# A change to a kernel

A Trainium2 kernel in raw Bass. Each change is traced through the code before it is run; then its result is given, and at the end why.

## The inputs

The reference program's inputs, by name, type and shape:

~~~text
x: float32 [8, 1024, 128]
adj: int32 [1024, 1024]
L0_gnn_Wq: float32 [128, 128]
L0_gnn_bq: float32 [128]
L0_gnn_Wk: float32 [128, 128]
L0_gnn_bk: float32 [128]
L0_gnn_Wv: float32 [128, 128]
L0_gnn_bv: float32 [128]
L0_gnn_Wo: float32 [128, 128]
L0_gnn_bo: float32 [128]
L0_gnn_gamma: float32 [128]
L0_gnn_beta: float32 [128]
L0_ffn_gate_w: float32 [128, 8]
L0_ffn_gate_b: float32 [8]
L0_ffn_W1: float32 [8, 128, 256]
L0_ffn_b1: float32 [8, 256]
L0_ffn_W2: float32 [8, 256, 128]
L0_ffn_b2: float32 [8, 128]
~~~

## The kernel

This version passes the check below. Parts that the changes do not touch are left out, as marked.

~~~python
from contextlib import ExitStack
import concourse.bass as bass
from concourse import mybir
ALU = mybir.AluOpType
ACT = mybir.ActivationFunctionType
AX = mybir.AxisListType
F32 = mybir.dt.float32
F16 = mybir.dt.float16
BF16 = mybir.dt.bfloat16
I32 = mybir.dt.int32
U32 = mybir.dt.uint32
P = 128
WSCALE = 256.0
EPS = 1e-5
LIMIT = 10.0
RSQRT_MAGIC = float(0x5F3759DF - 0x400000)
NEWTON = 3
STAT_STEPS = 7 + 3 * NEWTON
def gnn_moe(nc, x, adj, Wq, bq, Wk, bk, Wv, bv, Wo, bo, gamma, beta, gate_w, gate_b, W1, b1, W2, b2, out):
    NB, N, D = x.shape
    T = N // P
    HEADS, DH = 4, 32
    E, _, HID = W1.shape
    KH = HID // P
    HALF = N // 2
    TH = T // 2
    STEPS = 2 * T
    STACKS = 8
    GROUP = 4
    GROUPS = STEPS // GROUP
    RING = 2 * GROUP
    LAG = GROUP + 3
    assert D == P and HEADS * DH == D and N == 1024 and HALF == 512 and KH == 2 and E == 8
    QSCALE = float(DH) ** -0.5
    ctx = ExitStack()
    with ctx:
        def sb(name, shape, dt):
            return ctx.enter_context(nc.sbuf_tensor(name, shape, dt))
        def sem(name):
            return ctx.enter_context(nc.semaphore(name))
# ... lines 41 to 84 left out
        ctxT = sb("ctxT", [P, HALF], F32)
        vec_raw = ctxT[0:E * KH + 3, 0:P]
        res = sb("res", [P, TH, P], F32)
        wqkvo_raw = res
        stats = sb("stats", [P, 4 * T, 6], F32)
        mean, shift, msq, var_e, rstd = [
            sb(name, [P, NB * T], F32) for name in ("mean", "shift", "msq", "var_e", "rstd")]
        shift2 = sb("shift2", [P, TH], F32)
        stats2 = sb("stats2", [P, TH, 6], F32)
        mean2 = sb("mean2", [P, TH], F32)
        msq2 = sb("msq2", [P, TH], F32)
        var_e2 = sb("var_e2", [P, TH], F32)
        rstd2 = sb("rstd2", [P, TH], F32)
        hid = ctx_sb[:, :, :].rearrange("p (r k) n -> p r k n", k=KH)
        acc = clip_buf[:, 0:2 * HALF].rearrange("p (r t d) -> p r t d", r=2, t=TH)
        hid_hi = prob_buf[:, 0:2 * KH * HALF].bitcast(F16).rearrange("p (r k n) -> p r k n", r=4, k=KH)
        hid_lo = prob_buf[:, 2 * KH * HALF:4 * KH * HALF].bitcast(F16).rearrange("p (r k n) -> p r k n", r=4, k=KH)
        def from_limit(first, *dims):
            size = 1
            for d in dims:
                size *= d
            flat = limit[:, :, :].rearrange("p t n -> p (t n)").bitcast(F32)[:, first:first + size]
            return flat.rearrange("p (a b) -> p a b", b=dims[-1]) if len(dims) == 2 else flat
        TILES = NB * T
        SPANS = (slice(0, TILES - T), slice(TILES - T, TILES))
# ... lines 110 to 123 left out
        score_ps = ctx.enter_context(nc.psum_tensor("score_ps", [P, 4, HALF], F32))
        sum_ps = ctx.enter_context(nc.psum_tensor("sum_ps", [P, 2, HALF], F32))
        side_ps = ctx.enter_context(nc.psum_tensor("side_ps", [P, 2, HALF], F32))
        den_ps = side_ps[:, 1, 0:HALF // 2]
        logits_ps = score_ps[:, 0, :].rearrange("p (c n) -> p c n", n=TH * E)
        qk_dram = nc.dram_tensor("qk_dram", (4, P, N), F16, kind="Internal").ap()
        den_dram = nc.dram_tensor("den_dram", (2, P, HALF // 2), F32, kind="Internal").ap()
        def side(i):
            return side_ps[:, i, :]
        def side_tiles(i):
            return side_ps[:, i, :].rearrange("p (t d) -> p t d", t=TH)
# ... lines 135 to 150 left out
        shift2_ready = sem("shift2_ready")
# ... lines 152 to 170 left out
        ctx_copied = sem("ctx_copied")
        rinv_ready = sem("rinv_ready")
        rinv_stored = sem("rinv_stored")
        rspread_loaded = [sem(f"rspread_loaded{j}") for j in range(GROUP)]
        scaled_ready = sem("scaled_ready")
        chunk_added = sem("chunk_added")
        ctxT_ready = sem("ctxT_ready")
        wo_done = sem("wo_done")
        res_ready = sem("res_ready")
        norm2_step = sem("norm2_step")
        y_ready = sem("y_ready")
        y_scaled = sem("y_scaled")
        x1_ready = sem("x1_ready")
        b_norm_step = sem("b_norm_step")
        b_shift_ready = sem("b_shift_ready")
        xn2_even_ready = sem("xn2_even_ready")
        xn2_odd_ready = sem("xn2_odd_ready")
        x2T_done = sem("x2T_done")
        x2T_hi_ready = sem("x2T_hi_ready")
# ... lines 190 to 206 left out
        LAST = NB - 1
        CONSTS = 3 + E + 2 * GROUP + 2
        CHUNKS = 2 * NB
        MIDDLE = NB // 2
        GATE_OPS = 11
        BATCHES = (range(0, 1), range(1, NB - 4), range(NB - 4, NB))
        def wait(eng, s, value):
            if not isinstance(value, int) or value > 0:
                eng.wait_ge(s, value)
        def bodies(eng, body):
            body(0)
            with eng.Fori(0, (NB - 2) // 2) as i:
                body(2 * i + 1, 1)
                body(2 * i + 2, 0)
            body(LAST)
        out_v = out.rearrange("b (c t p) d -> b c p t d", c=2, t=TH)
        def from_all(v, b, t):
            return v.rearrange("p (b t) -> p b t", t=T)[:, b, t:t + 1]
        def x1_tiles(b):
            return x1[:, b, :].rearrange("p (t d) -> p t d", t=T)
        block = ctx.enter_context(nc.Block())
        @block.sync
        def _(sp):
            def load_x(i):
                first, end = BATCHES[i].start, BATCHES[i].stop
                sp.dma_start(x1[:, first:end, :].rearrange("p b (t d) -> p (b t) d", d=D),
                             x[first:end].rearrange("b (t p) d -> p (b t) d", p=P)).then_inc(x_loaded[i], 16)
# ... lines 234 to 253 left out
            def spread(b, i, steps=range(GROUP)):
                G = GROUPS * b + i
                if steps[0] == 0:
                    sp.wait_ge(rinv_ready, G + 1)
                    wait(sp, chunk_added, GROUP * G - GROUP + 1)
                    sp.dma_start(den_dram[i % 2], rinv[:]).then_inc(rinv_stored, 16)
                    sp.wait_ge(rinv_stored, 16 * G + 16)
                rows = den_dram[i % 2].rearrange("(h c j) q -> c j h q", h=HEADS, c=2)
                for j in steps:
                    if j:
                        wait(sp, chunk_added, GROUP * G - GROUP + j + 1)
                    for c in range(2):
                        sp.dma_start(rspread[:, j, c * (HALF // 2):(c + 1) * (HALF // 2)],
                                     rows[c, j].rearrange("h (o q) -> h o q", o=1).to_broadcast([HEADS, DH, HALF // 2])
                                     ).then_inc(rspread_loaded[j], 16)
            def body(b, par=None):
                par = b % 2 if par is None else par
                first, last = isinstance(b, int) and b == 0, isinstance(b, int) and b == LAST
                if not first:
                    spread(b - 1, GROUPS - 1)
                spread(b, 0)
                if first:
                    sp.wait_ge(ffn_step, 6)
                    load_x(2)
                spread(b, 1)
                spread(b, 2)
            bodies(sp, body)
            spread(LAST, GROUPS - 1)
            def store(b, half):
                sp.wait_ge(acc_done, E * (2 * b + half + 1))
                sp.dma_start(out_v[b, half], acc[:, half, :, :]).then_inc(stored[half], 16)
            with sp.Fori(0, NB) as b:
                store(b, 0)
                store(b, 1)
            sp.wait_ge(stored[0], 16 * NB)
            sp.wait_ge(stored[1], 16 * NB)
        @block.gpsimd
        def _(pool):
            pool.memset(ident[:], 0.0).then_inc(consts_ready, 1)
            pool.memset(identb[:], 0.0).then_inc(consts_ready, 1)
            pool.memset(gather[:], 0.0).then_inc(consts_ready, 1)
            pool.memset(mean2[:], 0.0).then_inc(x1_ready, 1)
            for e in range(E):
                pool.memset(expert_no[:, e:e + 1], float(e)).then_inc(consts_ready, 1)
            pool.wait_ge(consts_ready, 3)
            for c in range(2):
                for j in range(GROUP):
                    pool.memset(gather[:, c, j, (DH // 2) * c + j:(DH // 2) * (c + 1):GROUP], 1.0).then_inc(consts_ready, 1)
            for m in (ident, identb):
                pool.affine_select(out=m[:], in_=m[:], compare_op=ALU.not_equal, fill=1.0, base=0,
                                   pattern=[[-1, P]], channel_multiplier=1).then_inc(consts_ready, 1)
            def prep_low(bb, i):
                pool.wait_ge(qk_hi_ready, 4 * bb + i + 1)
                pool.tensor_tensor(qk_lo[:, i, :], qk[:, i, :], qk_hi[:, i, :], ALU.subtract).then_inc(qk_lo_ready, 1)
            def add_beta(bb):
                pool.wait_ge(xn_ready, 2 * bb + 2)
                pool.tensor_tensor(x1_tiles(bb), x1_tiles(bb), rows_bc[:, 2:3, :].to_broadcast([P, T, P]),
                                   ALU.add).then_inc(x_beta_ready, 1)
            def prep_xn_bo(bb, par):
                wait(pool, res_ready, 2 * (bb - 1))
                pool.tensor_tensor(xn_bo[:, par, :, :], xn[:], rows_bc[:, 0:1, :].to_broadcast([P, T, P]),
                                   ALU.add).then_inc(xn_bo_ready, 1)
            def normalise(b, s):
                g, k, half = STEPS * b + s, s % T, s // T
                n = 2 * b + half
                pool.wait_ge(ctx_copied, g + 1)
                pool.wait_ge(rspread_loaded[s % GROUP], 32 * (GROUPS * b + s // GROUP + 1))
                fresh, by = ctx_sb[:, s % RING, :], rspread[:, s % GROUP, :]
                if k == 0:
                    wait(pool, ctxT_ready, n)
                    pool.tensor_tensor(ctx_acc[:], fresh, by, ALU.mult).then_inc(chunk_added, 1)
                else:
                    pool.wait_ge(chunk_added, g)
                    pool.tensor_tensor(fresh, fresh, by, ALU.mult).then_inc(scaled_ready, 1)
                    pool.wait_ge(scaled_ready, (T - 1) * n + k)
                    pool.tensor_tensor(ctx_acc[:], ctx_acc[:], fresh, ALU.add).then_inc(chunk_added, 1)
            def post_final(b, half):
                n = 2 * b + half
                pool.wait_ge(x_beta_ready, b + 1)
                pool.wait_ge(y_ready, n + 1)
                pool.tensor_tensor(res[:], res[:], rows_bc[:, 1:2, :].to_broadcast([P, TH, P]),
                                   ALU.mult).then_inc(y_scaled, 1)
                pool.wait_ge(y_scaled, n + 1)
                x1_half = x1[:, b, half * HALF:half * HALF + HALF].rearrange("p (t d) -> p t d", t=TH)
                pool.tensor_tensor(x1_half, res[:], x1_half, ALU.add).then_inc(x1_ready, 1)
            for i in range(4):
                prep_low(0, i)
            pool.wait_ge(rows_loaded, 16 * 6)
            add_beta(0)
            prep_xn_bo(0, 0)
            pool.tensor_scalar(gate_raw[:], gate_raw[:], WSCALE, 1.0, ALU.mult, ALU.mult).then_inc(gate_step, 1)
            pool.wait_ge(gate_step, 1)
            pool.tensor_scalar(gate_hi[:], gate_raw[:], 1.0, 1.0, ALU.mult, ALU.mult).then_inc(gate_step, 1)
            pool.wait_ge(gate_step, 2)
            pool.tensor_tensor(gate_lo[:], gate_raw[:], gate_hi[:], ALU.subtract).then_inc(gate_step, 1)
            def split_ffn(n, hi, lo):
                pool.wait_ge(ffn_w_loaded, 16 * 2)
                pool.tensor_scalar(w_raw[n], w_raw[n], WSCALE, 1.0, ALU.mult, ALU.mult).then_inc(ffn_step, 1)
                pool.wait_ge(ffn_step, 3 * n + 1)
                pool.tensor_scalar(hi, w_raw[n], 1.0, 1.0, ALU.mult, ALU.mult).then_inc(ffn_step, 1)
                pool.wait_ge(ffn_step, 3 * n + 2)
                pool.tensor_tensor(lo, w_raw[n], hi, ALU.subtract).then_inc(ffn_step, 1)
            def body(b, par=None):
                par = b % 2 if par is None else par
                first, last = isinstance(b, int) and b == 0, isinstance(b, int) and b == LAST
                for s in range(STEPS):
                    if s in LOW_AT and not last:
                        prep_low(b + 1, LOW_AT.index(s))
                    if s == 9 and not first:
                        post_final(b - 1, 0)
                    if s >= LAG:
                        normalise(b, s - LAG)
                    elif not first:
                        normalise(b - 1, s - LAG + STEPS)
                    if s == 15 and not first:
                        post_final(b - 1, 1)
                    if s == 6 and not last:
                        add_beta(b + 1)
                    if s == 14 and not last:
                        prep_xn_bo(b + 1, 1 - par)
                    if s == 0 and first:
                        split_ffn(0, w1_hi[:, :, :].rearrange("p e h -> p (e h)"),
                                  w1_lo[:, :, :].rearrange("p e h -> p (e h)"))
                    if s == 4 and first:
                        split_ffn(1, w2_hi[:, :, :, :].rearrange("p e k d -> p (e k d)"),
                                  w2_lo[:, :, :, :].rearrange("p e k d -> p (e k d)"))
            LOW_AT = (7, 8, 9, 10)
            bodies(pool, body)
            for s in range(STEPS - LAG, STEPS):
                if s == STEPS - LAG + 2:
                    post_final(LAST, 0)
                normalise(LAST, s)
            post_final(LAST, 1)
            def hid_low(c, u):
                for k in range(KH):
                    pool.wait_ge(hid_hi_ready, 2 * (E * c + u) + k + 1)
                    pool.tensor_tensor(hid_lo[:, u % 4, k, :], hid[:, u % 4, k, :], hid_hi[:, u % 4, k, :],
                                       ALU.subtract).then_inc(hid_lo_ready, 1)
            def body_b(b, par=None):
                for half in range(2):
                    for u in range(E):
                        hid_low(2 * b + half, u)
            bodies(pool, body_b)
        @block.scalar
        def _(act):
# ... lines 399 to 405 left out
            def prep_xn(bb, c):
                if isinstance(bb, int) and bb < 2:
                    act.wait_ge(shift_ready, bb + 1)
                else:
                    act.wait_ge(shift_ready, 3)
                wait(act, xn_bo_ready, bb)
                for t in range(c * TH, c * TH + TH):
                    ins = act.activation(xn[:, t, :], x1_tiles(bb)[:, t, :], ACT.Identity,
                                         bias=from_all(shift[:, :], bb, t), scale=from_all(rstd[:, :], bb, t))
                ins.then_inc(xn_ready, 1)
            def post_y(n):
                act.wait_ge(shift2_ready, n + 1)
                for t in range(TH):
                    ins = act.activation(res[:, t, :], res[:, t, :], ACT.Identity,
                                         bias=shift2[:, t:t + 1], scale=rstd2[:, t:t + 1])
                ins.then_inc(y_ready, 1)
            def xT_high(bb, c, bank=0):
                act.wait_ge(xT_done, 2 * bb + c + 1)
                act.activation(xT_hi[:, c, :], side(bank), ACT.Copy).then_inc(xT_hi_ready, 1)
            def qk_bias(bb, i, bank=0):
                act.wait_ge(qk_proj_done, 4 * bb + i + 1)
                act.activation(qk[:, i, :], side(bank), ACT.Identity,
                               bias=bq_scaled[:] if i < 2 else vec[:, E * KH + 1:E * KH + 2],
                               scale=(QSCALE if i < 2 else 1.0) / WSCALE).then_inc(qk_ready, 1)
            def store_parts(bb, i):
                for part, (ready, src) in enumerate(((qk_hi_ready, qk_hi), (qk_lo_ready, qk_lo))):
                    act.wait_ge(ready, 4 * bb + 2 * i + 2)
                    act.dma_start(qk_dram[2 * i + part].rearrange("p (c n) -> p c n", c=2),
                                  src[:, 2 * i:2 * i + 2, :]).then_inc(parts_stored, 16)
            def stack_parts(bb, par, i):
                both = isinstance(bb, int) and bb == 0
                act.wait_ge(parts_stored, 64 * bb + (64 if both else 32 * i + 32))
                dst, order = ((qstack, (0, 0, 1, 1)), (kstack, (0, 1, 0, 1)))[i]
                for r, part in enumerate(order):
                    if r == 0:
                        wait(act, qk_done, 2 * STEPS * (bb - 1))
                    act.dma_start(dst[DH * r:DH * r + DH, par, :, :],
                                  qk_dram[2 * i + part].rearrange("(h d) n -> d h n", h=HEADS)).then_inc(stacked, 16)
            def v_copy(bb, par, c, bank=0):
                act.wait_ge(v_proj_done, 2 * bb + c + 1)
                act.activation(v_sb[:, par, c * TH:c * TH + TH, :], side_tiles(bank), ACT.Copy,
                               scale=1.0 / WSCALE).then_inc(v_ready, 1)
            def ctx_copy(b, s):
                g = STEPS * b + s
                act.wait_ge(ctx_done, g + 1)
                wait(act, chunk_added, g - RING + 1)
                act.activation(ctx_sb[:, s % RING, :], sum_ps[:, s % 2, :], ACT.Copy).then_inc(ctx_copied, 1)
            def ctxT_out(n):
                act.wait_ge(chunk_added, T * (n + 1))
                wait(act, wo_done, n)
                act.activation(ctxT[:], ctx_acc[:], ACT.Identity, bias=bv_total[:]).then_inc(ctxT_ready, 1)
            act.wait_ge(w_split, 5)
# ... lines 458 to 473 left out
            def exp(b, s):
                for u in range(2):
                    act.wait_ge(clip_done, 2 * STEPS * b + 2 * s + u + 1)
                    wait(act, ctx_done, STEPS * b + s - 1)
                    wait(act, den_added, STEPS * b + s - 1)
                    act.activation(probs[:, s % 2, 2 * u:2 * u + 2, :], clipped[:, s % 2, 2 * u:2 * u + 2, :],
                                   ACT.Exp).then_inc(exp_done, 1)
                    if u == 0:
                        if s:
                            ctx_copy(b, s - 1)
                        elif not (isinstance(b, int) and b == 0):
                            ctx_copy(b - 1, STEPS - 1)
            def body(b, par=None):
                par = b % 2 if par is None else par
                first, last = isinstance(b, int) and b == 0, isinstance(b, int) and b == LAST
                for s in range(STEPS):
                    exp(b, s)
                    if not last:
                        if s in (1, 2):
                            prep_xn(b + 1, s - 1)
                        if s in (3, 4):
                            xT_high(b + 1, s - 3)
                        if s in (5, 6, 7, 8):
                            qk_bias(b + 1, s - 5)
                        if s in (12, 13):
                            v_copy(b + 1, 1 - par, s - 12)
                        if s in (8, 11):
                            store_parts(b + 1, s // 11)
                        if s in (10, 12):
                            stack_parts(b + 1, 1 - par, s // 12)
                    if s == 7 and not first:
                        post_y(2 * b - 2)
                    if s == 15 and not first:
                        post_y(2 * b - 1)
                    if s == 7 and not first:
                        ctxT_out(2 * b - 1)
                    if s == 15:
                        ctxT_out(2 * b)
# ... lines 512 to 514 left out
            def xn2_even(b):
                wait(act, x2T_done, 2 * b - 1)
                for t in range(TH):
                    ins = act.activation(xn2[:, 0, t, :], x1_tiles(b)[:, t, :], ACT.Identity,
                                         bias=from_all(shift_b, b, t), scale=from_all(rstd_b, b, t))
                ins.then_inc(xn2_even_ready, 1)
            def x2T_high(b, half):
                c = 2 * b + half
                act.wait_ge(x2T_done, c + 1)
                act.activation(x2T_hi[:, c, :], sum_ps[:, half, :], ACT.Copy).then_inc(x2T_hi_ready, 1)
            def gate_weights(c, half):
                wait(act, acc_done, E * (c - 1))
                act.activation(cw[:, half, :, :], cw_chunks[:, c, :, :], ACT.Copy)
                act.activation(cw_s[:, half, :, :], cw_chunks[:, c, :, :], ACT.Copy,
                               scale=1.0 / WSCALE).then_inc(cw_copied, 1)
            def cwT_copy(c):
                act.wait_ge(cwT_done, c + 1)
                wait(act, b2_done, c)
                act.activation(cwT, side(1)[0:E, :], ACT.Copy).then_inc(cwT_ready, 1)
            def gelu(c, u):
                n = E * c + u
                for k in range(KH):
                    act.wait_ge(z_done, 2 * n + k + 1)
                    if k == 0:
                        wait(act, hid_lo_ready, 2 * (n - 3))
                    act.activation(hid[:, u % 4, k, :], score_ps[:, 2 * (u % 2) + k, :], ACT.Gelu,
                                   bias=vec[:, KH * u + k:KH * u + k + 1], scale=1.0 / WSCALE).then_inc(gelu_done, 1)
            def body_b(b, par=None):
                for half in range(2):
                    c = 2 * b + half
                    final = half == 1 and isinstance(b, int) and b == LAST
                    for u in range(E):
                        gelu(c, u)
                        if u == 2 and not final:
                            gate_weights(c + 1, 1 - half)
                        if u == 4 and not final:
                            cwT_copy(c + 1)
            def turn_high(b):
                x2T_high(b, 0)
                if not (isinstance(b, int) and b >= LAST - 1):
                    xn2_even(b + 1)
                x2T_high(b, 1)
            def gate_exps(i):
                act.wait_ge(gate_dve, GATE_OPS * i + 3)
                act.activation(logit[:, SPANS[i], :], logit[:, SPANS[i], :], ACT.Exp).then_inc(gate_exp, 1)
# ... lines 560 to 579 left out
        def _(dve):
            def rsqrt(part, bb, n, st, mean, sq, var_, y, shift, step, done):
                at = STAT_STEPS * bb
                if part == 0:
                    dve.wait_ge(step, at + 1)
                    dve.tensor_tensor(mean[:, 0:n], st[:, 0:n, 1], st[:, 0:n, 4], ALU.add)
                    dve.tensor_tensor(var_[:, 0:n], st[:, 0:n, 2], st[:, 0:n, 5], ALU.add)
                    dve.tensor_tensor(sq[:, 0:n], st[:, 0:n, 1], st[:, 0:n, 4], ALU.subtract).then_inc(step, 1)
                    dve.wait_ge(step, at + 2)
                    dve.tensor_tensor(sq[:, 0:n], sq[:, 0:n], sq[:, 0:n], ALU.mult).then_inc(step, 1)
                    dve.tensor_scalar(mean[:, 0:n], mean[:, 0:n], -0.5, None, ALU.mult)
                if part == 1:
                    dve.wait_ge(step, at + 3)
                    dve.scalar_tensor_tensor(out=var_[:, 0:n], in0=sq[:, 0:n], scalar=D / 4.0, in1=var_[:, 0:n],
                                             op0=ALU.mult, op1=ALU.add).then_inc(step, 1)
                    dve.wait_ge(step, at + 4)
                    dve.tensor_scalar(var_[:, 0:n], var_[:, 0:n], 0.5 / D, 0.5 * EPS, ALU.mult, ALU.add).then_inc(step, 1)
                if part == 2:
                    dve.wait_ge(step, at + 5)
                    dve.tensor_scalar(y[:, 0:n].bitcast(I32), var_[:, 0:n].bitcast(I32), 1, None,
                                      ALU.logical_shift_right).then_inc(step, 1)
                    dve.wait_ge(step, at + 6)
                    dve.tensor_scalar(y[:, 0:n].bitcast(I32), y[:, 0:n].bitcast(I32), -1.0, RSQRT_MAGIC,
                                      ALU.mult, ALU.add).then_inc(step, 1)
                if part >= 3:
                    i = part - 3
                    dve.wait_ge(step, at + 7 + 3 * i)
                    dve.tensor_tensor(sq[:, 0:n], y[:, 0:n], y[:, 0:n], ALU.mult).then_inc(step, 1)
                    dve.wait_ge(step, at + 8 + 3 * i)
                    dve.scalar_tensor_tensor(out=sq[:, 0:n], in0=sq[:, 0:n], scalar=-1.0, in1=var_[:, 0:n],
                                             op0=ALU.mult, op1=ALU.mult).then_inc(step, 1)
                    dve.wait_ge(step, at + 9 + 3 * i)
                    dve.scalar_tensor_tensor(out=y[:, 0:n], in0=sq[:, 0:n], scalar=1.5, in1=y[:, 0:n],
                                             op0=ALU.add, op1=ALU.mult).then_inc(step, 1)
                    if i == NEWTON - 1:
                        dve.wait_ge(step, at + STAT_STEPS)
                        dve.tensor_tensor(shift[:, 0:n], mean[:, 0:n], y[:, 0:n], ALU.mult).then_inc(done, 1)
            def batches_at(i):
                return BATCHES[2].start if i == 2 else 0
            def prep_stats(i, batches):
                dve.wait_ge(x_loaded[i], 16)
                for bb in batches:
                    for t in range(T):
                        ins = dve.bn_stats(stats[:, (bb - batches_at(i)) * T + t, :], x1_tiles(bb)[:, t, :])
                if batches[-1] == BATCHES[i][-1]:
                    ins.then_inc(norm_step, 1)
            def prep_rsqrt(i):
                span = slice(BATCHES[i].start * T, BATCHES[i].stop * T)
                for part in range(6):
                    rsqrt(part, i, span.stop - span.start, stats[:, span.start - batches_at(i) * T:span.stop - batches_at(i) * T, :], mean[:, span], msq[:, span],
                          var_e[:, span], rstd[:, span], shift[:, span], norm_step, shift_ready)
            def xT_low(bb, c, bank=0):
                dve.wait_ge(xT_hi_ready, 2 * bb + c + 1)
                dve.tensor_tensor(xT_lo[:, c, :], side(bank), xT_hi[:, c, :], ALU.subtract).then_inc(xT_lo_ready, 1)
            def qk_high(bb, i):
                dve.wait_ge(qk_ready, 4 * bb + i + 1)
                dve.tensor_copy(qk_hi[:, i, :], qk[:, i, :]).then_inc(qk_hi_ready, 1)
            def clip(b, s, u):
                dve.wait_ge(qk_done, 2 * STEPS * b + 2 * s + u + 1)
                wait(dve, exp_done, 2 * STEPS * b + 2 * s + u - 3)
                k, half = s % T, s // T
                dve.scalar_tensor_tensor(
                    out=clipped[:, s % 2, 2 * u:2 * u + 2, :], in0=score_ps[:, 2 * u:2 * u + 2, :], scalar=-LIMIT,
                    in1=limit[:, k:k + 1, half * HALF:half * HALF + HALF].to_broadcast([P, 2, HALF]),
                    op0=ALU.max, op1=ALU.min).then_inc(clip_done, 1)
            def invert(b, i):
                G = GROUPS * b + i
                dve.wait_ge(den_added, GROUP * (G + 1))
                wait(dve, rinv_stored, 16 * G)
                dve.reciprocal(rinv[:], den_ps).then_inc(rinv_ready, 1)
            def post_res(b, par, half):
                n = 2 * b + half
                dve.wait_ge(wo_done, n + 1)
                dve.wait_ge(x1_ready, n + 1)
                dve.wait_ge(xn_bo_ready, b + 1)
                dve.tensor_tensor(res[:], side_tiles(0), xn_bo[:, par, half * TH:half * TH + TH, :],
                                  ALU.add).then_inc(res_ready, 1)
            def post_stats(n):
                dve.wait_ge(res_ready, n + 1)
                for t in range(TH):
                    ins = dve.bn_stats(stats2[:, t, :], res[:, t, :])
                ins.then_inc(norm2_step, 1)
            def post_rsqrt(n, part):
                rsqrt(part, n, TH, stats2, mean2, msq2, var_e2, rstd2, shift2, norm2_step, shift2_ready)
            prep_stats(0, BATCHES[0])
            prep_rsqrt(0)
            dve.wait_ge(w_split, 2)
            dve.scalar_tensor_tensor(out=wqkv_lo[:], in0=side_tiles(0)[:, 0:3, :], scalar=WSCALE, in1=wqkv_hi[:],
                                     op0=ALU.mult, op1=ALU.subtract).then_inc(w_low, 1)
            for c in range(2):
                xT_low(0, c, c)
            for i in range(4):
                qk_high(0, i)
            for t in range(T):
                dve.wait_ge(adj_loaded[t], 16)
                dve.tensor_scalar(mask20[:, t, :, :], adj_raw[t].rearrange("p (k q) -> p k q", k=T), 0.0, 2 * LIMIT,
                                  ALU.not_equal, ALU.mult).then_inc(mask_made, 1)
            prep_stats(1, BATCHES[1])
            prep_rsqrt(1)
            def body(b, par=None):
                par = b % 2 if par is None else par
                first, last = isinstance(b, int) and b == 0, isinstance(b, int) and b == LAST
                for s in range(STEPS):
                    if first and s < T:
                        dve.wait_ge(limit_ready, s + 1)
                    if first and s == 0:
                        dve.wait_ge(mask_turned, T)
                    clip(b, s, 0)
                    if not first:
                        if s in (4, 5):
                            post_rsqrt(2 * b - 2, 1 + 2 * (s - 4))
                        if s == 6:
                            post_rsqrt(2 * b - 2, 5)
                        if s == 13:
                            post_stats(2 * b - 1)
                        if s == 14:
                            post_rsqrt(2 * b - 1, 1)
                        if s == 15:
                            post_rsqrt(2 * b - 1, 3)
                            post_rsqrt(2 * b - 1, 4)
                    clip(b, s, 1)
                    if first and s in (9, 10, 11, 13):
                        i = (9, 10, 11, 13).index(s)
                        prep_stats(2, BATCHES[2][i:i + 1])
                    if first and s == 14:
                        prep_rsqrt(2)
                    if not last:
                        if s in (4, 5):
                            xT_low(b + 1, s - 4)
                        if s in (6, 7, 8, 9):
                            qk_high(b + 1, s - 6)
                    if not first:
                        if s == 2:
                            post_res(b - 1, 1 - par, 0)
                        if s == 3:
                            post_stats(2 * b - 2)
                            post_rsqrt(2 * b - 2, 0)
                        if s == 12:
                            post_res(b - 1, 1 - par, 1)
                    if s % GROUP == 0:
                        if s:
                            invert(b, s // GROUP - 1)
                        elif not first:
                            invert(b - 1, GROUPS - 1)
                    if not first:
                        if s in (4, 5):
                            post_rsqrt(2 * b - 2, 2 + 2 * (s - 4))
                        if s == 13:
                            post_rsqrt(2 * b - 1, 0)
                        if s == 14:
                            post_rsqrt(2 * b - 1, 2)
                        if s == 15:
                            post_rsqrt(2 * b - 1, 5)
            bodies(dve, body)
            invert(LAST, GROUPS - 1)
            post_res(LAST, LAST % 2, 0)
            post_stats(2 * LAST)
            for part in range(6):
                post_rsqrt(2 * LAST, part)
            def x1_half(b, half):
                return x1[:, b, half * HALF:half * HALF + HALF].rearrange("p (t d) -> p t d", t=TH)
            def xn2_odd(b):
                wait(dve, x2T_done, 2 * b)
                for t in range(TH):
                    ins = dve.tensor_scalar(xn2[:, 1, t, :], x1_tiles(b)[:, TH + t, :], from_all(mean_b, b, TH + t),
                                            from_all(rstd_b, b, TH + t), ALU.add, ALU.mult)
                ins.then_inc(xn2_odd_ready, 1)
            def x2T_low(b, half):
                c = 2 * b + half
                dve.wait_ge(x2T_hi_ready, c + 1)
                dve.tensor_tensor(x2T_lo[:, c, :], sum_ps[:, half, :], x2T_hi[:, c, :], ALU.subtract).then_inc(x2T_lo_ready, 1)
            def b_stats(i, batches):
                for b in batches:
                    for t in range(T):
                        ins = dve.bn_stats(stats_b[:, b * T + t, :], x1_tiles(b)[:, t, :])
                ins.then_inc(b_norm_step, 1)
                span = SPANS[i]
                for part in range(6):
                    rsqrt(part, i, span.stop - span.start, stats_b[:, span, :], mean_b[:, span], msq_b[:, span],
                          var_b[:, span], rstd_b[:, span], shift_b[:, span], b_norm_step, b_shift_ready)
            def gate(i, chunks):
# ... lines 761 to 764 left out
                def per_tile(v):
                    return v.rearrange("p (t o) -> p t o", o=1).to_broadcast([P, n, E])
                dve.wait_ge(gate_done, chunks)
                dve.scalar_tensor_tensor(out=z, in0=score_ps[:, 0, :].rearrange("p (t e) -> p t e", e=E)[:, span, :],
                                         scalar=1.0 / WSCALE,
                                         in1=gate_b_bc[:, :].rearrange("p (o e) -> p o e", o=1).to_broadcast([P, n, E]),
                                         op0=ALU.mult, op1=ALU.add).then_inc(gate_dve, 1)
                dve.wait_ge(gate_dve, at + 1)
                dve.tensor_reduce(total, z, AX.X, ALU.max).then_inc(gate_dve, 1)
                dve.wait_ge(gate_dve, at + 2)
                dve.tensor_tensor(z, z, per_tile(total), ALU.subtract).then_inc(gate_dve, 1)
                dve.wait_ge(gate_exp, i + 1)
                dve.tensor_reduce(total, z, AX.X, ALU.add).then_inc(gate_dve, 1)
                dve.wait_ge(gate_dve, at + 4)
                dve.reciprocal(total, total).then_inc(gate_dve, 1)
                dve.wait_ge(gate_dve, at + 5)
                dve.tensor_tensor(prob, z, per_tile(total), ALU.mult).then_inc(gate_dve, 1)
                dve.wait_ge(gate_dve, at + 6)
                for t in range(n):
# ... lines 784 to 797 left out
                dve.wait_ge(gate_dve, at + 10)
                dve.tensor_tensor(first, first, second, ALU.add).then_inc(gate_dve, 1)
                dve.wait_ge(gate_dve, at + 11)
                dve.tensor_tensor(cw_all[:, span, :], first, prob, ALU.mult).then_inc(cw_ready, 1)
            def b_start(b, half):
                c = 2 * b + half
                dve.wait_ge(b2_done, c + 1)
                wait(dve, stored[half], 16 * b)
                dve.tensor_tensor(acc[:, half, :, :], side_tiles(0), x1_half(b, half), ALU.add).then_inc(acc_start, 1)
            def hid_high(c, u):
                n = E * c + u
                wait(dve, y_done, n - 3)
                for k in range(KH):
                    dve.wait_ge(gelu_done, 2 * n + k + 1)
                    dve.tensor_copy(hid_hi[:, u % 4, k, :], hid[:, u % 4, k, :]).then_inc(hid_hi_ready, 1)
            def add_up(c, half, u):
                n = E * c + u
                dve.wait_ge(y_done, n + 1)
                if u == 0:
                    dve.wait_ge(acc_start, c + 1)
                else:
                    dve.wait_ge(acc_done, n)
                for t in range(TH):
                    ins = dve.scalar_tensor_tensor(out=acc[:, half, t, :], in0=sum_ps[:, u % 2, t * P:t * P + P],
                                                   scalar=cw_s[:, half, t, u:u + 1], in1=acc[:, half, t, :],
                                                   op0=ALU.mult, op1=ALU.add)
                ins.then_inc(acc_done, 1)
            def body_b(b, par=None):
                for half in range(2):
                    c = 2 * b + half
                    nb, nh = (b, 1) if half == 0 else (b + 1, 0)
                    final = half == 1 and isinstance(b, int) and b == LAST
                    for u in range(E):
                        hid_high(c, u)
                        if not (u == 0 and half == 0 and isinstance(b, int) and b == 0):
                            pc, ph, pu = (c, half, u - 1) if u else (c - 1, 1 - half, E - 1)
                            add_up(pc, ph, pu)
                        if u == 7 and not final:
                            b_start(nb, nh)
            dve.wait_ge(x1_ready, 2 * LAST + 1)
            dve.wait_ge(exp_done, 2 * STEPS * NB)
            dve.wait_ge(den_added, STEPS * NB)
            dve.wait_ge(ctx_done, STEPS * NB)
            b_stats(0, range(LAST))
            def turn_low(b):
                x2T_low(b, 0)
                if not (isinstance(b, int) and b >= LAST - 1):
                    xn2_odd(b + 1)
                x2T_low(b, 1)
            dve.wait_ge(b_shift_ready, 1)
            xn2_odd(0)
            turn_low(0)
            with dve.Fori(1, MIDDLE) as b:
                turn_low(b)
            post_res(LAST, LAST % 2, 1)
            post_stats(2 * LAST + 1)
            for part in range(6):
                post_rsqrt(2 * LAST + 1, part)
            with dve.Fori(MIDDLE, LAST - 1) as b:
                turn_low(b)
            turn_low(LAST - 1)
            gate(0, 2 * LAST)
            dve.wait_ge(x1_ready, 2 * NB + 1)
            b_stats(1, (LAST,))
            dve.wait_ge(b_shift_ready, 2)
            xn2_odd(LAST)
            turn_low(LAST)
# ... lines 865 to 869 left out
        def _(pe):
            def turn(dst, src, idn):
                return pe.transpose(dst, src, idn)
            def three(dst, a_hi, a_lo, b_hi, b_lo):
                pe.matmul(dst, a_hi, b_hi, start=True, stop=False)
                pe.matmul(dst, a_hi, b_lo, start=False, stop=False)
                return pe.matmul(dst, a_lo, b_hi, start=False, stop=True)
# ... lines 877 to 883 left out
            def xT(bb, c, bank=0):
                pe.wait_ge(xn_ready, 2 * bb + c + 1)
                for t in range(TH):
                    ins = turn(side_tiles(bank)[:, t, :], xn[:, c * TH + t, :], ident[:])
                ins.then_inc(xT_done, 1)
            def qk_proj(bb, i, bank=0):
                c = i % 2
                pe.wait_ge(xT_lo_ready, 2 * bb + c + 1)
                three(side(bank), wqkv_hi[:, i // 2, :], wqkv_lo[:, i // 2, :], xT_hi[:, c, :],
                      xT_lo[:, c, :]).then_inc(qk_proj_done, 1)
            def v_proj(bb, c, bank=0):
                for t in range(TH):
                    ins = three(side_tiles(bank)[:, t, :], xT_hi[:, c, t * P:t * P + P], xT_lo[:, c, t * P:t * P + P],
                                wqkv_hi[:, 2, :], wqkv_lo[:, 2, :])
                ins.then_inc(v_proj_done, 1)
            def scores(b, par, s):
                k, half = s % T, s // T
                if s == 0:
                    pe.wait_ge(stacked, 16 * STACKS * (b + 1))
                for u in range(2):
                    wait(pe, clip_done, 2 * STEPS * b + 2 * s + u - 1)
                    for h in (2 * u, 2 * u + 1):
                        ins = pe.matmul(score_ps[:, h, :], kstack[:, par, h, k * P:k * P + P],
                                        qstack[:, par, h, half * HALF:half * HALF + HALF], start=True, stop=True)
                    ins.then_inc(qk_done, 1)
            def sums(b, par, s):
# ... lines 910 to 913 left out
                pe.wait_ge(exp_done, 2 * g + 2)
                wait(pe, ctx_copied, g - 1)
                def contexts():
                    for h in range(HEADS):
                        head = slice(DH * h, DH * h + DH)
                        ins = pe.matmul(sum_ps[head, s % 2, :], v_sb[:, par, k, head], probs[:, s % 2, h, :],
                                        start=True, stop=True, tile_position=(0, DH * h))
                    ins.then_inc(ctx_done, 1)
                def denominators():
                    if j == 0:
                        wait(pe, rinv_ready, G)
                    for c in range(2):
                        for h in range(HEADS):
                            ins = pe.matmul(den_ps[DH * h:DH * h + DH, :], gather[:, c, j, :],
                                            probs[:, s % 2, h, c * (HALF // 2):(c + 1) * (HALF // 2)],
                                            start=(j == 0 and c == 0), stop=(j == GROUP - 1 and c == 1),
                                            tile_position=(0, DH * h))
                    ins.then_inc(den_added, 1)
# ... lines 932 to 937 left out
            def wo(n):
                pe.wait_ge(ctxT_ready, n + 1)
                for t in range(TH):
                    ins = pe.matmul(side_tiles(0)[:, t, :], ctxT[:, t * P:t * P + P], woT[:], start=True, stop=True)
                ins.then_inc(wo_done, 1)
# ... lines 943 to 963 left out
            def body(b, par=None):
                par = b % 2 if par is None else par
                first, last = isinstance(b, int) and b == 0, isinstance(b, int) and b == LAST
                m, n, bb = 2 * b - 1, 2 * b, b + 1
                for s in range(STEPS):
                    if s + 1 < STEPS:
                        scores(b, par, s + 1)
                    elif not last:
                        scores(b + 1, 1 - par, 0)
                    if s == 0 and first:
                        pe.wait_ge(limit_ready, T)
                    if not last:
                        if s == 3:
                            wait(pe, res_ready, m)
                            xT(bb, 0)
                        if s == 4:
                            pe.wait_ge(xT_lo_ready, 2 * bb + 1)
                            xT(bb, 1)
                        if s in (5, 6, 7, 8):
                            if s == 5:
                                pe.wait_ge(xT_lo_ready, 2 * bb + 2)
                            else:
                                pe.wait_ge(qk_ready, 4 * bb + s - 5)
                            qk_proj(bb, s - 5)
                    if s == 11 and not first:
                        if last:
                            pe.wait_ge(res_ready, m)
                        else:
                            pe.wait_ge(qk_ready, 4 * bb + 4)
                        wo(m)
                    if s == 12 and not last:
                        if first:
                            pe.wait_ge(qk_ready, 4 * bb + 4)
                        else:
                            pe.wait_ge(res_ready, m + 1)
                        v_proj(bb, 0)
                    if s == 13 and not last:
                        pe.wait_ge(v_ready, 2 * bb + 1)
                        v_proj(bb, 1)
                    if s == 1 and not first:
                        pe.wait_ge(v_ready, 2 * b + 2)
                        wo(n - 2)
                    sums(b, par, s)
# ... lines 1007 to 1009 left out
            def x2T(b, half):
                c = 2 * b + half
                pe.wait_ge((xn2_even_ready, xn2_odd_ready)[half], b + 1)
                wait(pe, x2T_lo_ready, c - 1)
                for t in range(TH):
                    ins = turn(sum_ps[:, half, t * P:t * P + P], xn2[:, half, t, :], ident[:])
                ins.then_inc(x2T_done, 1)
            def gate(c):
                pe.wait_ge(x2T_lo_ready, c + 1)
                for t in range(TH):
                    ins = three(logits_ps[:, c, t * E:t * E + E], x2T_hi[:, c, t * P:t * P + P],
                                x2T_lo[:, c, t * P:t * P + P], gate_hi[:], gate_lo[:])
                ins.then_inc(gate_done, 1)
            def turn_cw(c, half):
                pe.wait_ge(cw_copied, c + 1)
                wait(pe, cwT_ready, c)
                for t in range(TH):
                    ins = turn(side(1)[0:E, t * P:t * P + P], cw[:, half, t, :], ident[:])
                ins.then_inc(cwT_done, 1)
            def weighted_b2(c):
                pe.wait_ge(cwT_ready, c + 1)
                wait(pe, acc_start, c)
                for t in range(TH):
                    ins = pe.matmul(side_tiles(0)[:, t, :], cwT[:, t * P:t * P + P], b2_sb[:], start=True, stop=True)
                ins.then_inc(b2_done, 1)
            def hidden(c, u):
                n = E * c + u
                wait(pe, gelu_done, 2 * n - 2)
                for k in range(KH):
                    three(score_ps[:, 2 * (u % 2) + k, :], w1_hi[:, u, k * P:k * P + P], w1_lo[:, u, k * P:k * P + P],
                          x2T_hi[:, c, :], x2T_lo[:, c, :]).then_inc(z_done, 1)
# ... lines 1041 to 1057 left out
            def turn_rows(b):
                x2T(b, 0)
                x2T(b, 1)
                if not (isinstance(b, int) and b == 0):
                    gate(2 * b - 2)
                    gate(2 * b - 1)
# ... lines 1064 to 1099 left out
_INS = ["x", "adj", "L0_gnn_Wq", "L0_gnn_bq", "L0_gnn_Wk", "L0_gnn_bk", "L0_gnn_Wv", "L0_gnn_bv", "L0_gnn_Wo",
        "L0_gnn_bo", "L0_gnn_gamma", "L0_gnn_beta", "L0_ffn_gate_w", "L0_ffn_gate_b", "L0_ffn_W1", "L0_ffn_b1",
        "L0_ffn_W2", "L0_ffn_b2"]
def kernel(**inputs):
# ... lines 1104 to 1108 left out
    for name in _INS:
        a = np.ascontiguousarray(inputs[name])
        arrays[f"in_{name}"] = a
        args.append(nc.dram_tensor(f"in_{name}", a.shape, mybir.dt.from_np(a.dtype), kind="ExternalInput").ap())
    out = nc.dram_tensor("out_x", inputs["x"].shape, F32, kind="ExternalOutput").ap()
# ... lines 1114 to 1117 left out
~~~

## The check

Each version is built for the chip and then run in the instruction-level simulator with its race detector on. The run must end, and the outputs must be finite and agree with the reference within bounds. A version can fail by a data race, a semaphore race, a deadlock, NaN or inf, wrong values, a read of memory that it has not written, or a refusal by the build. The simulator fills memory that was never written with NaN and refuses most reads of bytes that still belong to an earlier tile.

## Change 1, to the kernel above

~~~diff
--- before.py
+++ after.py
@@ -91,9 +91,7 @@
             sb(name, [P, NB * T], F32) for name in ("mean", "shift", "msq", "var_e", "rstd")]
         shift2 = sb("shift2", [P, TH], F32)
         stats2 = sb("stats2", [P, TH, 6], F32)
-        mean2 = sb("mean2", [P, TH], F32)
-        msq2 = sb("msq2", [P, TH], F32)
-        var_e2 = sb("var_e2", [P, TH], F32)
+        moments2 = sb("moments2", [P, TH, 2], F32)
         rstd2 = sb("rstd2", [P, TH], F32)
         hid = ctx_sb[:, :, :].rearrange("p (r k) n -> p r k n", k=KH)
         acc = clip_buf[:, 0:2 * HALF].rearrange("p (r t d) -> p r t d", r=2, t=TH)
@@ -177,7 +175,9 @@
         ctxT_ready = sem("ctxT_ready")
         wo_done = sem("wo_done")
         res_ready = sem("res_ready")
-        norm2_step = sem("norm2_step")
+        stats2_done = sem("stats2_done")
+        moments2_ready = sem("moments2_ready")
+        rstd2_ready = sem("rstd2_ready")
         y_ready = sem("y_ready")
         y_scaled = sem("y_scaled")
         x1_ready = sem("x1_ready")
@@ -292,7 +292,7 @@
             pool.memset(ident[:], 0.0).then_inc(consts_ready, 1)
             pool.memset(identb[:], 0.0).then_inc(consts_ready, 1)
             pool.memset(gather[:], 0.0).then_inc(consts_ready, 1)
-            pool.memset(mean2[:], 0.0).then_inc(x1_ready, 1)
+            pool.memset(shift2[:], 0.0).then_inc(x1_ready, 1)
             for e in range(E):
                 pool.memset(expert_no[:, e:e + 1], float(e)).then_inc(consts_ready, 1)
             pool.wait_ge(consts_ready, 3)
@@ -327,6 +327,13 @@
                     pool.tensor_tensor(fresh, fresh, by, ALU.mult).then_inc(scaled_ready, 1)
                     pool.wait_ge(scaled_ready, (T - 1) * n + k)
                     pool.tensor_tensor(ctx_acc[:], ctx_acc[:], fresh, ALU.add).then_inc(chunk_added, 1)
+            def post_root(n):
+                pool.wait_ge(moments2_ready, n + 1)
+                wait(pool, y_ready, n)
+                pool.tensor_scalar(rstd2[:], moments2[:, :, 1], EPS, -0.5, ALU.add, ALU.pow).then_inc(rstd2_ready, 1)
+                pool.wait_ge(rstd2_ready, n + 1)
+                pool.scalar_tensor_tensor(out=shift2[:], in0=moments2[:, :, 0], scalar=-1.0, in1=rstd2[:],
+                                          op0=ALU.mult, op1=ALU.mult).then_inc(shift2_ready, 1)
             def post_final(b, half):
                 n = 2 * b + half
                 pool.wait_ge(x_beta_ready, b + 1)
@@ -359,6 +366,10 @@
                 for s in range(STEPS):
                     if s in LOW_AT and not last:
                         prep_low(b + 1, LOW_AT.index(s))
+                    if s == 5 and not first:
+                        post_root(2 * b - 2)
+                    if s == 14 and not first:
+                        post_root(2 * b - 1)
                     if s == 9 and not first:
                         post_final(b - 1, 0)
                     if s >= LAG:
@@ -381,8 +392,11 @@
             bodies(pool, body)
             for s in range(STEPS - LAG, STEPS):
                 if s == STEPS - LAG + 2:
+                    post_root(2 * LAST)
+                if s == STEPS - LAG + 4:
                     post_final(LAST, 0)
                 normalise(LAST, s)
+            post_root(2 * LAST + 1)
             post_final(LAST, 1)
             def hid_low(c, u):
                 for k in range(KH):
@@ -656,11 +670,16 @@
                                   ALU.add).then_inc(res_ready, 1)
             def post_stats(n):
                 dve.wait_ge(res_ready, n + 1)
+                wait(dve, moments2_ready, n)
                 for t in range(TH):
                     ins = dve.bn_stats(stats2[:, t, :], res[:, t, :])
-                ins.then_inc(norm2_step, 1)
-            def post_rsqrt(n, part):
-                rsqrt(part, n, TH, stats2, mean2, msq2, var_e2, rstd2, shift2, norm2_step, shift2_ready)
+                ins.then_inc(stats2_done, 1)
+            def post_moments(n):
+                dve.wait_ge(stats2_done, n + 1)
+                wait(dve, shift2_ready, n)
+                for t in range(TH):
+                    ins = dve.bn_aggr(moments2[:, t, :], stats2[:, t, :])
+                ins.then_inc(moments2_ready, 1)
             prep_stats(0, BATCHES[0])
             prep_rsqrt(0)
             dve.wait_ge(w_split, 2)
@@ -686,17 +705,10 @@
                         dve.wait_ge(mask_turned, T)
                     clip(b, s, 0)
                     if not first:
-                        if s in (4, 5):
-                            post_rsqrt(2 * b - 2, 1 + 2 * (s - 4))
-                        if s == 6:
-                            post_rsqrt(2 * b - 2, 5)
+                        if s == 4:
+                            post_moments(2 * b - 2)
                         if s == 13:
                             post_stats(2 * b - 1)
-                        if s == 14:
-                            post_rsqrt(2 * b - 1, 1)
-                        if s == 15:
-                            post_rsqrt(2 * b - 1, 3)
-                            post_rsqrt(2 * b - 1, 4)
                     clip(b, s, 1)
                     if first and s in (9, 10, 11, 13):
                         i = (9, 10, 11, 13).index(s)
@@ -713,7 +725,6 @@
                             post_res(b - 1, 1 - par, 0)
                         if s == 3:
                             post_stats(2 * b - 2)
-                            post_rsqrt(2 * b - 2, 0)
                         if s == 12:
                             post_res(b - 1, 1 - par, 1)
                     if s % GROUP == 0:
@@ -722,20 +733,13 @@
                         elif not first:
                             invert(b - 1, GROUPS - 1)
                     if not first:
-                        if s in (4, 5):
-                            post_rsqrt(2 * b - 2, 2 + 2 * (s - 4))
                         if s == 13:
-                            post_rsqrt(2 * b - 1, 0)
-                        if s == 14:
-                            post_rsqrt(2 * b - 1, 2)
-                        if s == 15:
-                            post_rsqrt(2 * b - 1, 5)
+                            post_moments(2 * b - 1)
             bodies(dve, body)
             invert(LAST, GROUPS - 1)
             post_res(LAST, LAST % 2, 0)
             post_stats(2 * LAST)
-            for part in range(6):
-                post_rsqrt(2 * LAST, part)
+            post_moments(2 * LAST)
             def x1_half(b, half):
                 return x1[:, b, half * HALF:half * HALF + HALF].rearrange("p (t d) -> p t d", t=TH)
             def xn2_odd(b):
@@ -851,8 +855,7 @@
                 turn_low(b)
             post_res(LAST, LAST % 2, 1)
             post_stats(2 * LAST + 1)
-            for part in range(6):
-                post_rsqrt(2 * LAST + 1, part)
+            post_moments(2 * LAST + 1)
             with dve.Fori(MIDDLE, LAST - 1) as b:
                 turn_low(b)
             turn_low(LAST - 1)
~~~

### Trace

**Step 1. The diff, hunk by hunk.**
- Buffers: `mean2`, `msq2`, `var_e2` (each [P, 4] F32) go; `moments2` [P, 4, 2] F32 comes. The data held in SBUF falls by 16 bytes per partition.
- Semaphores: `norm2_step` goes; `stats2_done`, `moments2_ready`, `rstd2_ready` come.
- The Pool memset that raises `x1_ready` to 1 now writes `shift2`.
- New Pool `post_root(n)`: reads `moments2`, writes `rstd2` and `shift2`, raises `rstd2_ready` and `shift2_ready`.
- Pool body: `post_root(2b-2)` at s=5, `post_root(2b-1)` at s=14.
- Pool tail: `post_root(2*LAST)` at s=11, `post_final(LAST, 0)` from s=11 to s=13, `post_root(2*LAST+1)` after the loop.
- DVE: `post_stats` gains a wait; `post_moments` (`bn_aggr`) replaces `post_rsqrt`, at s=4 and s=13 and twice in the tail.

**Step 2. Arithmetic.** The old code formed `mean = -0.5*(m1+m4)`, the variance `(M1+M2+(D/4)(m1-m4)^2)/D`, and `shift = mean*y`. `bn_aggr` over the two triples of `stats2[:, t, :]` gives mean and population variance in `moments2[:, t, 0:2]`. `(var + EPS) ** -0.5` is the reciprocal root, and `(mean * -1.0) * rstd2` is the same negative shift. The old halved variance served only the integer seed and Newton's 1.5 form. `post_y` uses `scale=rstd2`, `bias=shift2`. The sign and factor agree.

**Step 3. Are the new operands legal?** All new operands are F32 in SBUF, so Pool touches no PSUM. `moments2[:, :, 1]` is four elements, step 8 bytes, aligned. Partitions come from dim 0. `bn_aggr` takes [P, 6] to [P, 2]. Is `ALU.pow` accepted on Pool, and `scalar_tensor_tensor` there? The Trainium skill does not say for either; it only describes Pool running elementwise work as software kernels. The printed code uses `tensor_scalar` on Pool with `mult` and `scalar_tensor_tensor` only on DVE. No line shows a refusal, so this stays as residual risk.

**Step 4. `stats2`.** `post_stats(n)` waits `moments2_ready >= n`, so all aggregations through n-1 are complete before an overwrite. `post_moments(n)` waits `stats2_done >= n+1`, attached to the fourth `bn_stats`. The Trainium skill ("VectorE: DVE Perf Modes") warns that the DRAIN after every DVE op does not make a same-engine read-after-write safe; here this semaphore provides the order.

**Step 5. `moments2`.** Writer `post_moments(n)` waits `shift2_ready >= n`. That increment belongs to the second Pool operation of n-1, which started after `rstd2_ready >= n`, hence after the first Pool read finished. Both readers are closed. The reader waits `moments2_ready >= n+1`, on the fourth `bn_aggr`. For n=0, 1, a middle value and 2*LAST+1, each count rises by exactly one per n.

**Step 6. `rstd2` and `shift2`.** `post_root(n)` waits `y_ready >= n`, which comes from the last activation of `post_y(n-1)`. For n=0 this wait is trivial, inside Fori or not. The second operation reads `rstd2` after `wait_ge(rstd2_ready, n + 1)`. `post_y(n)` waits `shift2_ready >= n+1`, and through it the `rstd2` write. Does the early `memset(shift2)` collide with the first `post_root`? Its increment is `x1_ready` = 1, needed by DVE `post_res(b=0, half 0)`, which leads through `res_ready`, `stats2_done` and `moments2_ready` to the Pool write. That chain orders them.

**Step 7. `res`.** `bn_stats` reads `res`; then `moments2_ready`, `shift2_ready`, and only then ACT rewrites `res` in place. The next `post_res` waits `x1_ready >= n+1`, so for n+1 it needs `post_final(n)`. Nothing was lost with the removed waits.

**Step 8. Can Pool s=5 deadlock?** Take b=1, n=0. Pool waits for DVE at s=4, having done `normalise(0, 13)`, so `chunk_added` = 14. DVE needs `post_res` at s=2: `wo_done >= 1` from PE s=1, `ctxT_ready >= 1` from ACT s=15 of body 0, which needs `chunk_added >= 8`. `clip(1,4,0)` needs `exp_done >= 37`, that is `exp(1,2)` u=0. The copies before it are up to g=16, needing `chunk_added >= 9`. `sums` at s=0 needs `rinv_ready >= 4`, from `invert(0, 3)` in DVE s=0, whose `rinv_stored >= 48` comes from `spread(0, 2)` with `chunk_added >= 5`. All are met with 14. ACT then reaches `post_y(0)` at s=7: its last copy, g=22, needs `chunk_added >= 15`, which Pool supplies at s=5 after `post_root`.

**Step 9. Pool s=14.** For b=1, n=1, Pool has done `normalise(1, 6)`, so `chunk_added` = 23. DVE's s=12 `post_res` needs `wo_done >= 2`, from PE s=11; that needs `ctxT_ready >= 2`, ACT s=7, `chunk_added >= 16`. It also needs `x1_ready >= 2`, given by `post_final(0, 0)` at Pool s=9, whose `y_ready >= 1` follows from step 8. `clip(1,13,1)` needs `exp_done >= 56`, `exp(1,11)` u=1, with the g=26 copy needing `chunk_added >= 19`. `invert(1, 2)` needs `rinv_stored >= 96`, from `spread(1, 1)` with `chunk_added >= 17`. Thus `post_moments(1)` is reached. ACT then does `post_y(1)` at s=15, where its g=30 copy needs 23, already present; `ctxT_out(2)` needs 24 from Pool s=14. Pool s=15 `post_final(0, 1)` gets `y_ready >= 2`. Later b shift all numbers alike.

**Step 10. Tail.** At s=11, Pool waits for moments 2*LAST, with `chunk_added` = 16*LAST+11. DVE needs `invert(LAST, 3)` (`den_added` full, `rinv_stored` from `spread(LAST, 2)` at 16*LAST+5) and `wo(2*LAST)` (`ctxT_out` at 16*LAST+8). `x1_ready >= 2*LAST+1` came from body LAST s=15. The old `post_final(LAST, 0)` waited at this same point for the whole chain, so the hidden `wo` and `post_y` calls could not have needed `normalise(LAST, 11)`. Moving `post_final` two steps later delays only `x1_ready`; DVE's `post_res(LAST, 1)` waits for it, and Pool's remaining `normalise` steps do not need DVE work behind that wait. Then `post_moments(2*LAST+1)` feeds `post_root` and `post_final(LAST, 1)`.

**Step 11. Left-out lines.** The ACT tail, the PE tail and parts of `sums` are not printed; no printed line uses a removed name.

**Step 12. Weighing.** The riskiest new access is Pool rewriting `rstd2` while ACT may still read it; `wait(pool, y_ready, n)` closes it. DVE rewriting `moments2` is closed by `wait(dve, shift2_ready, n)`. No cycle appears. What remains is a refusal of the two new Pool forms, which no line shows. The forecast is a pass.

Verdict before the run: it passes the check (chance of passing: 73 in 100).

### Result

The version was refused by the build.

~~~text
AssertionError: tensor_scalar on nc.gpsimd: op0=add and op1=pow must each be one of bypass, add, subtract, mult, max, min, is_equal, is_gt, is_ge, is_le, is_lt, the Pool engine's TENSOR_SCALAR op set (neuron-cc: NCC_IXCG966 "Instruction engine check failed (Pool)"; a bit-vector op pair is a Vector-engine-only form there, NCC_IBIR766). not_equal and the bit-vector ops run on nc.vector.tensor_scalar; divide, pow, mod and abs_max on neither engine's tensor_scalar
  line 392, in _: bodies(pool, body)
  line 219, in bodies: body(2 * i + 1, 1)
  line 370, in body: post_root(2 * b - 2)
  line 333, in post_root: pool.tensor_scalar(rstd2[:], moments2[:, :, 1], EPS, -0.5, ALU.add, ALU.pow).then_inc(rstd2_ready, 1)
~~~

## Trying a fix

Step 3 left this open. The build refuses `op1=pow` in `post_root`'s Pool `tensor_scalar`, outside the listed set; `nc.vector` lacks it too. The repair needs a DVE seed and Pool Newton steps from add and mult, also replacing the Pool `scalar_tensor_tensor`, which no printed passing line uses.

~~~diff
--- before.py
+++ after.py
@@ -93,4 +93,5 @@
         stats2 = sb("stats2", [P, TH, 6], F32)
         moments2 = sb("moments2", [P, TH, 2], F32)
+        half_var2 = sb("half_var2", [P, TH], F32)
         rstd2 = sb("rstd2", [P, TH], F32)
         hid = ctx_sb[:, :, :].rearrange("p (r k) n -> p r k n", k=KH)
@@ -329,10 +330,20 @@
                     pool.tensor_tensor(ctx_acc[:], ctx_acc[:], fresh, ALU.add).then_inc(chunk_added, 1)
             def post_root(n):
-                pool.wait_ge(moments2_ready, n + 1)
+                pool.wait_ge(moments2_ready, 4 * n + 4)
                 wait(pool, y_ready, n)
-                pool.tensor_scalar(rstd2[:], moments2[:, :, 1], EPS, -0.5, ALU.add, ALU.pow).then_inc(rstd2_ready, 1)
-                pool.wait_ge(rstd2_ready, n + 1)
-                pool.scalar_tensor_tensor(out=shift2[:], in0=moments2[:, :, 0], scalar=-1.0, in1=rstd2[:],
-                                          op0=ALU.mult, op1=ALU.mult).then_inc(shift2_ready, 1)
+                at = (4 * NEWTON + 1) * n
+                for i in range(NEWTON):
+                    wait(pool, rstd2_ready, at + 4 * i)
+                    pool.tensor_tensor(shift2[:], rstd2[:], rstd2[:], ALU.mult).then_inc(rstd2_ready, 1)
+                    pool.wait_ge(rstd2_ready, at + 4 * i + 1)
+                    pool.tensor_tensor(shift2[:], shift2[:], half_var2[:], ALU.mult).then_inc(rstd2_ready, 1)
+                    pool.wait_ge(rstd2_ready, at + 4 * i + 2)
+                    pool.tensor_scalar(shift2[:], shift2[:], -1.0, 1.5, ALU.mult, ALU.add).then_inc(rstd2_ready, 1)
+                    pool.wait_ge(rstd2_ready, at + 4 * i + 3)
+                    pool.tensor_tensor(rstd2[:], rstd2[:], shift2[:], ALU.mult).then_inc(rstd2_ready, 1)
+                pool.wait_ge(rstd2_ready, at + 4 * NEWTON)
+                pool.tensor_scalar(shift2[:], moments2[:, :, 0], -1.0, 1.0, ALU.mult, ALU.mult).then_inc(rstd2_ready, 1)
+                pool.wait_ge(rstd2_ready, at + 4 * NEWTON + 1)
+                pool.tensor_tensor(shift2[:], shift2[:], rstd2[:], ALU.mult).then_inc(shift2_ready, 1)
             def post_final(b, half):
                 n = 2 * b + half
@@ -671,5 +682,5 @@
             def post_stats(n):
                 dve.wait_ge(res_ready, n + 1)
-                wait(dve, moments2_ready, n)
+                wait(dve, moments2_ready, 4 * n)
                 for t in range(TH):
                     ins = dve.bn_stats(stats2[:, t, :], res[:, t, :])
@@ -681,4 +692,12 @@
                     ins = dve.bn_aggr(moments2[:, t, :], stats2[:, t, :])
                 ins.then_inc(moments2_ready, 1)
+                dve.wait_ge(moments2_ready, 4 * n + 1)
+                dve.tensor_scalar(half_var2[:], moments2[:, :, 1], 0.5, 0.5 * EPS, ALU.mult, ALU.add).then_inc(moments2_ready, 1)
+                dve.wait_ge(moments2_ready, 4 * n + 2)
+                dve.tensor_scalar(rstd2[:, :].bitcast(I32), half_var2[:, :].bitcast(I32), 1, None,
+                                  ALU.logical_shift_right).then_inc(moments2_ready, 1)
+                dve.wait_ge(moments2_ready, 4 * n + 3)
+                dve.tensor_scalar(rstd2[:, :].bitcast(I32), rstd2[:, :].bitcast(I32), -1.0, RSQRT_MAGIC,
+                                  ALU.mult, ALU.add).then_inc(moments2_ready, 1)
             prep_stats(0, BATCHES[0])
             prep_rsqrt(0)
~~~

Pool keeps only add and mult; the integer seed repeats the DVE forms of `rsqrt`. `moments2_ready` now rises by 4 per half and `rstd2_ready` by 13, and every wait uses those counts. `post_res` already orders the DVE seed after the previous `post_y`. Data tiles total 48 bytes per partition, as in the passing kernel. The main risk left is `bn_aggr`, whose form no run has yet confirmed; a pass is likely. Chance of passing: 83 in 100.

The patched version passed the check.

The run confirms that the build accepts the patched `post_root` and that the outputs stay within bounds, though the patched version was not run on a chip. It cures the fault. "The repair needs a DVE seed" is too strong: the pass shows only that one suffices. The patch gives up the two-instruction Pool root: Pool now issues 14 instructions per `n`, and DVE takes back three. No run tested alone whether the Pool `scalar_tensor_tensor` had to go.

## Why change 1 failed

The rule comes from the message: what a Pool `tensor_scalar` may do is a fixed op set, and both of its ops must be in it. The message names no dtype, shape or semaphore as a cause. Before the change the root was built on DVE by `rsqrt`, from a shift, `mult` and `add`, so no `pow` was needed.

`body(0)` builds because `post_root` stands under `not first`; the next call that `bodies` makes, inside its loop, reaches it at `s == 5`.

The trace in hindsight. Step 3 asked the right question, "Is `ALU.pow` accepted on Pool", and left it open with "No line shows a refusal". Step 12 then turned that into a forecast of a pass. It was assumed that an op the printed code never gives this instruction is usable.

The printed code gave a warning, though no proof. Every printed Pool `tensor_scalar` in the passing kernel uses `ALU.mult, ALU.mult`, and `rsqrt` builds the root from `RSQRT_MAGIC` and Newton steps without any `pow`. The op set is a builder rule, given by the message.

The counts in steps 8 and 9 hold when recounted: 14 and 23 chunks added before the two `post_root` calls, and `exp_done` of 37 and 56. Steps 4 to 6 also match the printed waits of change 1. The refused build exercised none of these orderings. The patched version ran with the same placement of `post_root` and `post_moments`, with new counts for `moments2_ready` and `rstd2_ready`, and passed.

To carry over. When a change moves arithmetic to Pool, check each ALU op against the set allowed for that exact instruction on that engine: here `pow` is refused in a Pool `tensor_scalar`, while the patched version reaches the root with `mult` and `add` on Pool from a seed made on DVE. An op and instruction pairing that the passing code never uses is an open question that should weigh on the forecast.
